# Graph layer with GRU update, routing, three attentions and feed-forward

A Trainium2 kernel in raw Bass, and a series of changes to it. Each change is traced through the code, then its result is given.

The kernel runs one graph layer over 1250 nodes: edge messages, a GRU update, layer norms, a small router, three eight-head attentions and a feed-forward block. Most products are formed from high and low fp16 halves: pe accumulates high×high and the two cross products in PSUM, act evacuates the high half, and dve subtracts to get the low half. Attention finds each query's maximum in a first scoring pass, feeds it back as extra operand rows, exponentiates on act, and normalises on dve. SBUF pages and PSUM banks are reused by hand through the whole kernel. Every engine has its own instruction stream, and counted semaphores such as `f_mm`, `f_act`, `t_ev`, `ln_out` and `m_sh` order all hand-overs.

## The inputs

The reference program's inputs, by name, type and shape:

~~~text
x: float32 [1250, 512]
src: int32 [20000]
dst: int32 [20000]
edge_attr_128: float32 [20000, 128]
L0_gnn_W1: float32 [512, 640]
L0_gnn_b1: float32 [512]
L0_gnn_W2: float32 [512, 512]
L0_gnn_b2: float32 [512]
L0_gnn_W_ih: float32 [1536, 512]
L0_gnn_W_hh: float32 [1536, 512]
L0_gnn_b_ih: float32 [1536]
L0_gnn_b_hh: float32 [1536]
L0_gnn_gamma: float32 [512]
L0_gnn_beta: float32 [512]
L0_gnn_run_mean: float32 [512]
L0_gnn_run_var: float32 [512]
L0_ffn_router_w1: float32 [128, 512]
L0_ffn_router_b1: float32 [128]
L0_ffn_router_w2: float32 [8, 128]
L0_ffn_router_b2: float32 [8]
L0_ffn_norm_s_w: float32 [512]
L0_ffn_norm_s_b: float32 [512]
L0_ffn_norm_t_w: float32 [512]
L0_ffn_norm_t_b: float32 [512]
L0_ffn_sp_in_w: float32 [4, 1536, 512]
L0_ffn_sp_in_b: float32 [4, 1536]
L0_ffn_sp_out_w: float32 [4, 512, 512]
L0_ffn_sp_out_b: float32 [4, 512]
L0_ffn_tq_w: float32 [4, 512, 512]
L0_ffn_tq_b: float32 [4, 512]
L0_ffn_tk_w: float32 [4, 512, 512]
L0_ffn_tk_b: float32 [4, 512]
L0_ffn_tv_w: float32 [4, 512, 512]
L0_ffn_tv_b: float32 [4, 512]
L0_ffn_tp_w: float32 [4, 512, 512]
L0_ffn_tp_b: float32 [4, 512]
L0_ffn_cross_in_w: float32 [1536, 512]
L0_ffn_cross_in_b: float32 [1536]
L0_ffn_cross_out_w: float32 [512, 512]
L0_ffn_cross_out_b: float32 [512]
L0_ffn_norm_mlp_w: float32 [512]
L0_ffn_norm_mlp_b: float32 [512]
L0_ffn_mlp_w1: float32 [2048, 512]
L0_ffn_mlp_b1: float32 [2048]
L0_ffn_mlp_w2: float32 [512, 2048]
L0_ffn_mlp_b2: float32 [512]
~~~

## The kernel

This version passes the check below. Parts that the changes do not touch are left out, as marked.

~~~python
from contextlib import ExitStack
import numpy as np
import concourse.bass as bass
from concourse import mybir
F32 = mybir.dt.float32
F16 = mybir.dt.float16
I32 = mybir.dt.int32
U32 = mybir.dt.uint32
ALU = mybir.AluOpType
ACT = mybir.ActivationFunctionType
AX = mybir.AxisListType
N = 1250
E = 20000
D = 512
ED = 128
P = 125
NT = N // P
ET = E // P
GE = 4
NG = ET // GE
GW = GE * P
KD = D // 128
H = 8
HD = D // H
FF = 4 * D
CH = [(0, 500), (500, 500), (1000, 250)]
PB = 2 * P
NC = len(CH)
SG = 64.0
SF = 16.0
EPS = 1e-5
QK_SCALE = HD ** -0.5
MASKED = -60000.0
MASK_GAIN = 2048.0
R32, R16 = 3, 5
AHEAD = 3
PAGE = 5160
EXPERTS = 4
VEC = {}
# ... lines 40 to 43 left out
NV = sum(n for _, n in VEC.values())
ROW = {"b1": 0, "b2": 1, "cv": 2, "cout": 3, "m2": 4}
def program(nc, a, out):
    ctx = ExitStack()
    with ctx:
        def sb(name, shape, dt):
            return ctx.enter_context(nc.sbuf_tensor(name, shape, dt))
        def sem(name):
            return ctx.enter_context(nc.semaphore(name))
        bank = [ctx.enter_context(nc.psum_tensor(f"bank{i}", [128, 512], F32)) for i in range(8)]
# ... lines 54 to 60 left out
        t32 = scratch[:, 0:1536].rearrange("p (c n) -> p c n", c=NC)
        rowst = scratch[:, 1536:2560].rearrange("p (c n) -> p c n", c=2)
        eah = scratch[:, 0:500].bitcast(F16).rearrange("p (c n) -> p c n", c=2)
        eal = scratch[:, 500:1000].bitcast(F16).rearrange("p (c n) -> p c n", c=2)
        ident = sb("ident", [128, 128], F32)
        gain16 = sb("gain16", [128, 128], F16)
        negdiag = sb("negdiag", [NT, NT], F32)
        ones32 = sb("ones32", [P, 1], F32)
        ones16 = sb("ones16", [P, 1], F16)
        blockdiag = sb("blockdiag", [NT, NT, P], F16)
        turns = sb("turns", [128, 1250], F32)
        srcs = turns[0:P, 512:512 + ET].bitcast(I32)
        dstf = turns[0:P, 672:672 + ET]
# ... lines 74 to 97 left out
        def vcol(name, i=0, n=1):
            at = VEC[name][0] + i
            return vec[:, bass.ds(at, n)]
        def rows(p):
            return page[p][0:P, 0:NT * D].rearrange("p (t d) -> p t d", t=NT)
        def cols(p):
            return page[p][:, 0:KD * N].rearrange("p (k n) -> p k n", k=KD)
        def split(p):
            return page[p][:, 0:KD * N].bitcast(F16).rearrange("p (s k n) -> p s k n", s=2, k=KD)
        def exps32(x, v, w):
            at = v % R32 * 500
            return page[x["p"]][0:P, at:at + w]
        def exps16(x, v, w, part):
            at = R32 * 500 + (2 * (v % R16) + part) * 250
            return page[x["p"]][0:P, at:at + 250].bitcast(F16)[:, 0:w]
        def values(x):
            return page[x["v"]][0:P, 0:NT * H * 129 // 2].bitcast(F16)
        def hidden(s, m, i, n0, w):
            return pages[:, 2 * s * PAGE:2 * s * PAGE + 8 * N].bitcast(F16)[:, bass.ds((4 * m + i) * N + n0, w)]
# ... lines 117 to 133 left out
        proj_d = nc.dram_tensor("proj_d", (N, D), F32, kind="Internal").ap()
        x1_d = nc.dram_tensor("x1_d", (P, NT * D), F32, kind="Internal").ap()
        xl_d = nc.dram_tensor("xl_d", (P, NT * D), F32, kind="Internal").ap()
        xt_d = nc.dram_tensor("xt_d", (128, KD * N), F32, kind="Internal").ap()
        win_d = nc.dram_tensor("win_d", (NG, 4), I32, kind="Internal").ap()
        in_ld = sem("in_ld")
        x_ld = sem("x_ld")
        pool_c = sem("pool_c")
        dve_c = sem("dve_c")
        link_s = sem("link_s")
        ln_var = sem("ln_var")
        ln_sd = sem("ln_sd")
        ln_out = sem("ln_out")
        ln_tile = sem("ln_tile")
        f_mm = sem("f_mm")
        f_act = sem("f_act")
        f_lo = sem("f_lo")
        t_mm = sem("t_mm")
        t_ev = sem("t_ev")
        v_hi = sem("v_hi")
# ... lines 154 to 204 left out
        o_bc = sem("o_bc")
        o_norm = sem("o_norm")
        o_hi = sem("o_hi")
        o_ev = sem("o_ev")
        o_st = sem("o_st")
        y_st = sem("y_st")
        co_stats = sem("co_stats")
        F_TILES, T_TILES, LOWS = {}, {}, {}
        g = l = t = 0
        for name, kind, tiles, low in [
                ("hT", "F", KD * NC, 1), ("P", "T", NT, 0), ("aggT", "F", KD * NC, 1), ("M", "F", KD * NC, 1),
                ("r", "F", KD * NC, 0), ("z", "F", KD * NC, 0), ("n", "F", KD * NC, 0), ("x1", "T", NT, 0),
                ("xn", "F", KD * NC, 1), ("xt", "F", KD * NC, 1),
# ... lines 218 to 232 left out
        def since(v, units, ring):
            return ring if v >= ring else v + units - max(w for w in range(units) if w % ring == v)
        def f_read(name):
            return F_TILES[name][1] + NC
        def f_split(name):
            return LOWS[name][1] + NC
        def t_read(name):
            return T_TILES[name][1] + 2
        UNITS = [("w1a", "w1T", None, 0, 0, KD, SG, "P"), ("w1b", "w1T", None, D, 0, 1, SG, "aggT"),
# ... lines 242 to 254 left out
        UNIT = {u[0]: i for i, u in enumerate(UNITS)}
        SLOT = {u[0]: i % 4 for i, u in enumerate(UNITS)}
        BEFORE = {u[0]: UNITS[i - 4][7] if i >= 4 else None for i, u in enumerate(UNITS)}
# ... lines 258 to 260 left out
        def slot(name):
            i = SLOT[name]
            return slots[:, i] if i < 4 else extra[:, i - 4]
        CHUNKS = [(i, k) for i, u in enumerate(UNITS) for k in range(u[5])]
        SPLIT_AT = {}
        for n, (i, k) in enumerate(CHUNKS):
            SPLIT_AT[UNITS[i][0]] = n + 1
        FIRST_AFTER_EDGES = CHUNKS.index((UNIT["hhr"], 0))
        ATT = [dict(n="s", q=7, k=3, ring=2, v=6, o=4, p=1, causal=False),
# ... lines 270 to 286 left out
        def maximum_units(causal):
            if causal:
                return [[(t, k0, min(w, (t + 1) * P - k0), 0, (t + 1) * P - k0 <= w)]
                        for t in range(NT) for k0, w in CH if k0 < (t + 1) * P]
            return ([[(t, k0, w, 0, False)] for t in range(NT) for k0, w in CH[0:2]]
                    + [[(t + r, CH[2][0], PB, r * PB, False) for r in range(2)] for t in range(0, NT, 2)])
# ... lines 293 to 304 left out
        ATT_END = [dict(u=x["u0"] + len(x["units"]) * H, a=x["a0"] + len(x["maxima"]) * H, b=x["b0"] + NC * H)
                   for x in ATT]
        E_BANKS = (0, 1, 6, 7)
        S_BANKS, M_BANKS, O_BANKS = (0, 1, 7), (2, 5), (3, 4)
        def due(x, u, after, head, before):
            nu = len(x["units"])
            for e, c in sorted(x["ends"].items()):
                if e + after == u:
                    yield head, c
                elif e + after - nu == u and before:
                    yield before, c
        def head_loop(engine, body):
            body((0, 0, 0), None, (1, 0, 1))
            with engine.Fori(0, H // 2 - 1) as i:
                body((2 * i + 1, i, 1), (2 * i, i, 0), (2 * i + 2, i + 1, 0))
                body((2 * i + 2, i + 1, 0), (2 * i + 1, i, 1), (2 * i + 3, i + 1, 1))
            body((H - 1, H // 2 - 1, 1), (H - 2, H // 2 - 1, 0), None)
        def tail(x, steps):
            nu = len(x["units"])
            for u in range(nu, nu + 6):
                for after, step in steps:
                    for hd, c in due(x, u, after, (H - 1, H // 2 - 1, 1), None):
                        step(hd, c)
        def operands(x, par):
            return [page[x["ring"]][:, 0:KD * N].bitcast(F16)[:, (4 * par + j) * N:(4 * par + j + 1) * N]
                    for j in range(4)]
# ... lines 331 to 356 left out
                def part(src, hi_lo):
                    return page[src][64 * par:64 * par + 64, 0:KD * N].bitcast(F16)[:, bass.ds(i * N + hi_lo * KD * N, N)]
# ... lines 359 to 370 left out
                def head(hd, before, after):
                    if after:
                        sp.wait_ge(s_sc, x["u0"] + hd[0] * nu + 1)
                        load_operands(x, *after[1:])
# ... lines 375 to 489 left out
        def _(pe):
            def f_gemm(name, units, start_waits):
                for s, v in start_waits:
                    pe.wait_ge(s, v)
                for u in units:
                    pe.wait_ge(w_split, SPLIT_AT[u[0]])
                g0 = F_TILES[name][0]
                with pe.Fori(0, KD) as i:
                    for c, (n0, w) in enumerate(CH):
                        pe.wait_ge(f_act, g0 + i * NC + c + 1)
                        todo = [(u, xp, s, r, k) for u, xp in units for k in range(KD)
                                for s, r in ((0, 0), (0, 1), (1, 0))]
                        for m, (u, xp, s, r, k) in enumerate(todo):
                            mm = pe.matmul(bank[c][:, 0:w], slot(u)[:, s, k, bass.ds(i * 128, 128)],
                                           split(xp)[:, r, k, n0:n0 + w], start=(m == 0), stop=(m == len(todo) - 1))
                        mm.then_inc(f_mm, 1)
            def f_transpose(name, src, start_waits):
                for s, v in start_waits:
                    pe.wait_ge(s, v)
                g0 = F_TILES[name][0]
                for k in range(KD):
                    for c, (n0, w) in enumerate(CH):
                        pe.wait_ge(f_act, g0 + k * NC + c + 1)
                        for q in range(w // P):
                            mm = pe.transpose(bank[c][:, q * P:(q + 1) * P],
                                              rows(src)[:, n0 // P + q, k * 128:(k + 1) * 128], ident[0:P, 0:P])
                        mm.then_inc(f_mm, 1)
            def t_gemm(name, pairs, start_waits):
                for s, v in start_waits:
                    pe.wait_ge(s, v)
                t0 = T_TILES[name][0]
                with pe.Fori(0, NT // 2) as i:
                    for b in range(2):
                        pe.wait_ge(t_ev, t0 + 2 * i + b + 1)
                        todo = [(x, u, k, s, r) for x, u in pairs for k in range(KD)
                                for s, r in ((0, 0), (0, 1), (1, 0))]
                        for m, (x, u, k, s, r) in enumerate(todo):
                            mm = pe.matmul(bank[3 + b][0:P, :], x(s, k, bass.ds((2 * i + b) * P, P)),
                                           slot(u)[:, r, k, :], start=(m == 0), stop=(m == len(todo) - 1))
                        mm.then_inc(t_mm, 1)
            def of(p):
                return lambda s, k, n: split(p)[:, s, k, n]
# ... lines 532 to 573 left out
            pe.wait_ge(agg_done, 1)
            pe.transpose(bank[7][0:NT, 0:P], cnt[:], ident[0:P, 0:P]).then_inc(c_mt, 1)
            f_transpose("aggT", 5, [])
            pe.wait_ge(f_lo, f_split("aggT"))
# ... lines 578 to 607 left out
            t0 = T_TILES["x1"][0]
            for j in range(NT):
                pe.wait_ge(t_ev, t0 + j + 1)
                for k in range(KD):
                    mm = pe.transpose(bank[3 + j % 2][0:P, k * 128:(k + 1) * 128], cols(2)[:, k, j * P:(j + 1) * P], ident[:])
                mm.then_inc(t_mm, 1)
            for j in range(NT):
                pe.wait_ge(ln_tile, j + 1)
                for k in range(KD):
                    mm = pe.matmul(bank[7][:, k:k + 1], rows(2)[:, j, k * 128:(k + 1) * 128], ones32[:],
                                   start=(j == 0 and k == 0), stop=(j == NT - 1), skip_group_check=True)
            mm.then_inc(r_mm, 1)
            pe.wait_ge(r_act, 1)
            pe.wait_ge(rw_ld, 48)
            for k in range(KD):
                mm = pe.matmul(bank[7][:, 8:9], rw1[:, k, :], rs[:, k:k + 1], start=(k == 0), stop=(k == KD - 1))
            mm.then_inc(r_mm, 1)
            pe.wait_ge(r_act, 2)
            pe.matmul(bank[7][0:1, 16:24], rs[:, 4:5], rw2[:], start=True, stop=True).then_inc(r_mm, 1)
            f_transpose("xn", 3, [(ln_out, 2)])
            f_transpose("xt", 3, [])
            def queries_keys(at, x):
                n = at["n"]
                pe.wait_ge(w_split, SPLIT_AT[n + "k" if n == "c" else n + "q"])
                pe.wait_ge(f_lo, f_split({"s": "xn", "t": "cq", "c": "to"}[n]))
                if n != "c":
                    f_gemm(n + "q", [(n + "q", x)], [])
                f_gemm(n + "k", [(n + "k", x)], [])
            def attention(a, x, source):
# ... lines 637 to 684 left out
                                       stop=(u in x["ends"] and m == len(todo) - 1), skip_group_check=True)
                    mm.then_inc(s_pv, 1)
                def big_loaded(i, par):
                    pe.wait_ge(big_ld[par], 64 * (4 * a + 1) + 64 * i)
                def small_loaded(i, par):
                    pe.wait_ge(small_ld[par], 32 * (4 * a + 1) + 32 * i)
                    pe.wait_ge(m_sh, x["h0"] + 2 * i + par + 1)
                def turn(h, par):
                    pe.wait_ge(m_all, x["h0"] + h + 1)
                    pe.transpose(bank[M_BANKS[0]][0:NT, 0:P], mx[:, par, :], ident[0:P, 0:P]).then_inc(m_t, 1)
                def turn_sums(hd, c):
                    n = x["b0"] + NC * hd[0] + c
                    pe.wait_ge(o_raw, n + 1 + 2)
                    pe.wait_ge(o_norm, n - 1 + 1 + 1)
                    for j in range(CH[c][1] // P):
                        mm = pe.matmul(bank[6][0:P, 504 + j:505 + j],
                                       oraw[HD:HD + 1, (hd[2] * NC + c) % 2, j * P:(j + 1) * P],
                                       ident[HD:HD + 1, HD:HD + 1], start=(j == 0), stop=(j == CH[c][1] // P - 1),
                                       skip_group_check=True)
                    mm.then_inc(o_den, 1)
                def spread(hd, c):
# ... lines 706 to 710 left out
                    mm.then_inc(o_bc, 1)
                def head(hd, before, after):
                    h, _, par = hd
                    for u in range(nu):
# ... lines 715 to 734 left out
                for j in range(NT):
                    pe.wait_ge(t_ev, t0 + j + 1)
                    for k in range(KD):
                        for m, (p, r) in enumerate(((0, 0), (0, 1), (1, 0))):
                            mm = pe.matmul(bank[3 + j % 2][0:P, :], split(source)[:, p, k, j * P:(j + 1) * P],
                                           slot(x["n"] + "v")[:, r, k, :], start=(k == 0 and m == 0),
                                           stop=(k == KD - 1 and m == 2))
                    mm.then_inc(t_mm, 1)
                    for e in x["first"][j]:
                        if e == 0:
# ... lines 745 to 747 left out
                turn(0, 0)
                pe.wait_ge(t_ev, t_read(x["n"] + "v"))
                pe.wait_ge(v_lo, (a + 1) * NT + 1)
                pe.wait_ge(eight, a + 1)
# ... lines 752 to 756 left out
            def attention_over(k):
                return [(o_ev, ATT_END[k]["b"] + 2), (s_exp, ATT_END[k]["u"] + 3), (a_mx, ATT_END[k]["a"] + 2)]
# ... lines 759 to 763 left out
            pe.wait_ge(pool_c, 12)
            attention(1, ATT[1], 5)
            f_gemm("to", [("to", 5)], attention_over(1) + [(w_split, SPLIT_AT["to"])])
            queries_keys(ATT[2], 4)
            attention(2, ATT[2], 4)
            t_gemm("co", [(of(4), "co")], attention_over(2) + [(w_split, SPLIT_AT["co"])])
            f_transpose("h2", 3, [(ln_out, 3)])
            for i in range(4):
                f_gemm(f"up{i}", [(f"up{i}", 6)], [(f_lo, f_split("h2")), (w_split, SPLIT_AT[f"up{i}"])])
            t_gemm("down", [(lambda s, k, n, i=i: wide[s][:, 4 * i + k, n], f"down{i}") for i in range(4)],
                   [(f_lo, f_split("up3")), (w_split, SPLIT_AT["down3"])])
        @block.scalar
        def _(act):
            def f_tile(name, i, c, w, t_dst, hi_dst, func, scale, bias):
                g, lw = F_TILES[name][0] + i * NC + c, LOWS[name][0] + i * NC + c
                act.wait_ge(f_mm, g + 1)
                act.wait_ge(f_lo, lw + 1)
                act.activation(t_dst, bank[c][:, 0:w], func, bias=bias, scale=scale)
                act.activation(hi_dst, bank[c][:, 0:w], func, bias=bias, scale=scale).then_inc(f_act, 1)
            def f_evac(name, dst, scale, bias, func=ACT.Identity):
                with act.Fori(0, KD) as i:
                    for c, (n0, w) in enumerate(CH):
                        f_tile(name, i, c, w, t32[:, c, 0:w], dst(0, i, n0, w), func, scale, bias(i))
            def page_of(p):
                return lambda s, i, n0, w: page[p][:, 0:KD * N].bitcast(F16)[:, bass.ds(i * N + s * KD * N + n0, w)]
            def layer_norm_sd(k):
                act.wait_ge(ln_var, k)
                act.activation(rstd[:], rstd[:], ACT.Sqrt).then_inc(ln_sd, 1)
            def vecs(name):
                return lambda i: vcol(name, i)
            for j in range(NT):
                act.dma_start(rows(1)[:, j, :], a["x"][j * P:(j + 1) * P, :]).then_inc(x_ld, 16)
            act.wait_ge(ln_var, 1)
            act.activation(bns[:, 0, :], bns[:, 0, :], ACT.Sqrt)
# ... lines 798 to 801 left out
            def attributes(n0, s):
                act.wait_ge(ea_ld[s], 16 * ((n0 - s) // 2 + 1) if isinstance(n0, int) else n0[1])
                n0 = n0 if isinstance(n0, int) else n0[0]
                if not isinstance(n0, int) or n0:
                    act.wait_ge(e_mm, n0 * GE)
                act.activation(eah[:, s, :], eas[:, s, :], ACT.Copy).then_inc(ea_hi, 1)
            def relus(n0, s):
                behind = act.value_load(win[:, bass.ds(n0 * 4 + 3, 1)], min_val=NT, max_val=NG * NT + NT)
                act.wait_ge(s_mm, behind)
                for q in range(GE):
                    n = n0 * GE + q
                    act.wait_ge(e_sum, n + 1 + 2 * GE)
                    act.activation(relu[:, s * GE + q, 0, :], esum[:, q % 2, :], ACT.Relu).then_inc(e_hi, 1)
# ... lines 815 to 826 left out
            for gate, p, b in (("r", 6, 0), ("z", 7, KD)):
                with act.Fori(0, KD) as i:
                    for c, (n0, w) in enumerate(CH):
                        act.wait_ge(f_mm, F_TILES[gate][0] + i * NC + c + 1)
                        act.activation(page[p][:, bass.ds(i * N + n0, w)], bank[c][:, 0:w], ACT.Sigmoid,
                                       bias=bsum[:, bass.ds(i + b, 1)], scale=1.0 / SG).then_inc(f_act, 1)
            with act.Fori(0, KD) as i:
                for c, (n0, w) in enumerate(CH):
                    act.wait_ge(n_hr, i * NC + c + 1)
                    act.activation(page[4][:, bass.ds(i * N + n0, w)], t32[:, c, 0:w], ACT.Tanh,
                                   bias=vcol("b_ih", i + 2 * KD), scale=1.0 / SG).then_inc(f_act, 1)
            act.wait_ge(t_ev, t_read("x1"))
            act.dma_start(x1_d, page[1][0:P, 0:NT * D]).then_inc(sp_io, 16)
            layer_norm_sd(2)
            layer_norm_sd(3)
            act.wait_ge(ln_tile, NT)
            act.dma_start(xl_d, page[2][0:P, 0:NT * D]).then_inc(sp_io, 16)
            act.wait_ge(r_mm, 1)
            act.activation(rs[:, 0:KD], bank[7][:, 0:KD], ACT.Copy, scale=1.0 / N).then_inc(r_act, 1)
            act.wait_ge(r_mm, 2)
            act.activation(rs[:, 4:5], bank[7][:, 8:9], ACT.Gelu, bias=vcol("rb1")).then_inc(r_act, 1)
            for name, hi, w_, b_ in (("xn", 4, "ns_w", "ns_b"), ("xt", 5, "nt_w", "nt_b")):
# ... lines 849 to 854 left out
            def value_highs(x, a):
                t0 = T_TILES[x["n"] + "v"][0]
                with act.Fori(0, NT // 2) as i:
                    for b in range(2):
                        act.wait_ge(t_ev, t0 + 2 * i + b + 1 + 2)
                        act.activation(
                            values(x)[:, bass.ds((2 * i + b) * H * 129, H * 129)].rearrange(
                                "p (h c) -> p h c", h=H)[:, :, 0:HD],
                            rowst[0:P, b, :].rearrange("p (h c) -> p h c", h=H), ACT.Copy).then_inc(v_hi, 1)
            def exponentials(x):
                nu = len(x["units"])
                def exps(h, par, u):
                    n, v = x["u0"] + h * nu + u, par * nu + u
                    w = sum(piece[2] for piece in x["units"][u][1])
                    b = bank[S_BANKS[v % 3]]
                    act.wait_ge(s_sc, n + 1)
                    act.wait_ge(s_plo, n - since(v, 2 * nu, R32) + 1 + R32)
                    act.activation(exps32(x, v, w), b[0:P, 0:w], ACT.Exp, scale=QK_SCALE)
                    act.wait_ge(s_pv, n - since(v, 2 * nu, R16) + 1 + R16)
                    act.activation(exps16(x, v, w, 0), b[0:P, 0:w], ACT.Exp, scale=QK_SCALE).then_inc(s_exp, 1)
                def shifts(h, par):
                    act.wait_ge(m_t, x["h0"] + h + 1)
                    for t in range(NT):
                        last = act.activation(operands(x, par)[3][HD:HD + NT, t * P:(t + 1) * P], bank[M_BANKS[0]][0:NT, 0:P],
                                              ACT.Copy, scale=negdiag[:, t:t + 1])
                    last.then_inc(m_sh, 1)
                def outputs(hd, c):
                    n, at = x["b0"] + NC * hd[0] + c, (hd[2] * NC + c) % 2
                    u = [e for e in x["ends"] if x["ends"][e] == c][0]
                    act.wait_ge(s_pv, x["u0"] + hd[0] * nu + u + 1 + R16)
                    act.wait_ge(o_norm, n - 2 + 1 + 1)
                    act.activation(oraw[:, at, 0:CH[c][1]], bank[O_BANKS[at]][0:HD + 1, 0:CH[c][1]],
                                   ACT.Copy).then_inc(o_raw, 1)
                def output_high(hd, c):
                    n, (n0, w) = x["b0"] + NC * hd[0] + c, CH[c]
                    at = slice(64 * hd[2], 64 * hd[2] + 64)
                    act.wait_ge(o_norm, n + 1 + 1)
                    act.activation(page[x["o"]][at, 0:KD * N].bitcast(F16)[:, bass.ds(hd[1] * N + n0, w)],
                                   onorm[at, 0:w], ACT.Copy).then_inc(o_hi, 1)
                def head(hd, before, after):
                    for u in range(nu):
                        if u + 2 < nu:
                            exps(hd[0], hd[2], u + 2)
                        elif after:
                            exps(after[0], after[2], u + 2 - nu)
                        for one in due(x, u, 0, hd, before):
                            outputs(*one)
                        for one in due(x, u, 4, hd, before):
                            output_high(*one)
                        if after and u == nu - 5:
                            shifts(after[0], after[2])
                shifts(0, 0)
                for u in range(2):
                    exps(0, 0, u)
                head_loop(act, head)
                tail(x, [(4, output_high)])
            x = ATT[0]
            act.wait_ge(eb_ld, 32)
# ... lines 913 to 949 left out
        def _(dve):
            class Chain:
                start, k = 0, 0
            chain = Chain()
            def link(ins):
                chain.k += 1
                ins.then_inc(link_s, 1)
                dve.wait_ge(link_s, chain.start + chain.k)
            def row_stats(j, src):
                return dve.bn_stats(stats[:, j, :], rows(src)[:, j, :])
            def layer_norm(k, src, dst, have_stats=False, tile_out=None):
                if not have_stats:
                    for j in range(NT):
                        last = row_stats(j, src)
                    link(last)
                for j in range(NT):
                    last = dve.bn_aggr(mv[:, j, :], stats[:, j, :])
                link(last)
                dve.tensor_scalar(rstd[:], mv[:, :, 1], EPS, None, ALU.add).then_inc(ln_var, 1)
                dve.wait_ge(ln_sd, k)
                link(dve.reciprocal(rstd[:], rstd[:]))
                for j in range(NT):
                    last = dve.tensor_scalar(rows(dst)[:, j, :], rows(src)[:, j, :], mv[:, j, 0:1], rstd[:, j:j + 1],
                                             ALU.subtract, ALU.mult)
                    if tile_out:
                        last.then_inc(ln_tile, 1)
                        tile_out(j)
                if tile_out:
                    dve.wait_ge(ln_tile, NT)
                else:
                    last.then_inc(ln_out, 1)
                    dve.wait_ge(ln_out, k - 1 if k > 1 else k)
            def low(name, i, c, w, t_src, hi_src, lo_dst):
                dve.wait_ge(f_act, F_TILES[name][0] + i * NC + c + 1 + NC)
                dve.tensor_tensor(lo_dst, t_src, hi_src, ALU.subtract).then_inc(f_lo, 1)
            def page_of(p):
                return lambda s, i, n0, w: page[p][:, 0:KD * N].bitcast(F16)[:, bass.ds(i * N + s * KD * N + n0, w)]
            def f_lows(name, dst):
                with dve.Fori(0, KD) as i:
                    for c, (n0, w) in enumerate(CH):
                        low(name, i, c, w, t32[:, c, 0:w], dst(0, i, n0, w), dst(1, i, n0, w))
            dve.memset(ones16[:], 1.0)
            dve.memset(ones32[:], 1.0)
            dve.memset(rows(5), 0.0)
            dve.memset(lg[:], -3e38)
            link(dve.memset(cnt[:], 0.0))
            dve.wait_ge(pool_c, 8)
            dve.tensor_scalar(negdiag[:], ident[0:NT, 0:NT], -QK_SCALE, None, ALU.mult)
            dve.tensor_scalar(gain16[:], ident[:], MASK_GAIN, None, ALU.mult).then_inc(dve_c, 1)
            dve.wait_ge(in_ld, 64)
            dve.tensor_tensor(bsum[:, 0:8], vec[:, VEC["b_ih"][0]:VEC["b_ih"][0] + 8],
                              vec[:, VEC["b_hh"][0]:VEC["b_hh"][0] + 8], ALU.add)
            dve.tensor_scalar(bsum[:, 8:12], vec[:, VEC["b_hh"][0] + 8:VEC["b_hh"][0] + 12], SG, None, ALU.mult)
            v0 = VEC["gamma"][0]
# ... lines 1004 to 1031 left out
            with dve.Fori(0, NT // 2) as i:
                for b in range(2):
                    dve.wait_ge(t_mm, t0 + 2 * i + b + 1)
                    dve.wait_ge(p_st[b], 16 * i + 16)
                    dve.scalar_tensor_tensor(out=rowst[0:P, b, :], in0=bank[3 + b][0:P, :], scalar=1.0 / SG,
                                             in1=rowb[:], op0=ALU.mult, op1=ALU.add).then_inc(t_ev, 1)
            def tiles(n0, s, gath_done):
                def relu_low(q):
                    dve.wait_ge(e_hi, n0 * GE + q + 1 + 2)
                    dve.scalar_tensor_tensor(out=relu[:, s * GE + q, 1, :], in0=esum[:, q % 2, :], scalar=0.0,
                                             in1=relu[:, s * GE + q, 0, :], op0=ALU.max,
                                             op1=ALU.subtract).then_inc(e_lo, 1)
# ... lines 1044 to 1054 left out
            def windows(n0):
                first, end, number = (dve.value_load(win[:, bass.ds(n0 * 4 + c, 1)], min_val=lo, max_val=hi)
                                      for c, lo, hi in ((0, 0, NT - 1), (1, 1, NT), (2, 1, NG * NT + NT)))
                with dve.Fori(first, end) as j:
# ... lines 1059 to 1062 left out
                    dve.tensor_tensor(cnt[:, bass.ds(j, 1)], cnt[:, bass.ds(j, 1)], bank[5][0:P, 0:1],
                                      ALU.add).then_inc(s_add, 1)
            dve.wait_ge(win_io, 32)
            tiles(0, 0, 16)
# ... lines 1067 to 1073 left out
            windows(NG - 1)
            dve.memset(stats[:], 0.0).then_inc(agg_done, 1)
            f_lows("aggT", page_of(4))
            dve.wait_ge(c_mt, 1)
# ... lines 1078 to 1089 left out
            link(dve.tensor_tensor(bns[:, 1, :], vec[:, v0 + 4:v0 + 8], bns[:, 1, :], ALU.subtract))
            def new_front(i, c, n0, w):
                dve.wait_ge(f_mm, F_TILES["n"][0] + i * NC + c + 1)
                r = page[6][:, bass.ds(i * N + n0, w)]
                link(dve.scalar_tensor_tensor(out=t32[:, c, 0:w], in0=bank[5 + c][:, 0:w],
                                              scalar=bsum[:, bass.ds(i + 8, 1)], in1=r, op0=ALU.add, op1=ALU.mult))
                dve.tensor_tensor(t32[:, c, 0:w], t32[:, c, 0:w], bank[c][:, 0:w], ALU.add).then_inc(n_hr, 1)
            def new_back(i):
                n, h, d, z = (page[p][:, bass.ds(i * N, N)] for p in (4, 2, 6, 7))
                dve.wait_ge(f_act, F_TILES["n"][0] + (i + 1) * NC + NC)
                link(dve.tensor_tensor(d, h, n, ALU.subtract))
                link(dve.tensor_tensor(d, d, z, ALU.mult))
                link(dve.tensor_tensor(d, d, n, ALU.add))
                link(dve.tensor_scalar(d, d, bns[:, 0, bass.ds(i, 1)], bns[:, 1, bass.ds(i, 1)], ALU.mult, ALU.add))
                dve.tensor_tensor(h, h, d, ALU.add).then_inc(n_new, 1)
            base = chain.start + chain.k
            links = NC + 4
            dve.wait_ge(f_act, f_read("z"))
            for c, (n0, w) in enumerate(CH):
                new_front(0, c, n0, w)
            base += NC
            with dve.Fori(0, KD - 1) as i:
                chain.start, chain.k = base + i * links, 0
                for c, (n0, w) in enumerate(CH):
                    new_front(i + 1, c, n0, w)
                new_back(i)
                assert chain.k == links
            chain.start, chain.k = base + (KD - 1) * links, 0
            new_back(KD - 1)
            t0 = T_TILES["x1"][0]
            for j in range(NT + 1):
                if j < NT:
                    dve.wait_ge(t_mm, t0 + j + 1)
                    dve.tensor_tensor(rows(1)[:, j, :], rows(1)[:, j, :], bank[3 + j % 2][0:P, :], ALU.add).then_inc(t_ev, 1)
                if j:
                    dve.wait_ge(t_ev, t0 + j + 2)
                    last = row_stats(j - 1, 1)
            link(last)
            def next_stats(j):
                if j:
                    dve.wait_ge(ln_tile, j)
                    row_stats(j - 1, 2)
            layer_norm(2, 1, 2, True, next_stats)
            link(row_stats(NT - 1, 2))
            layer_norm(3, 2, 3, True)
            dve.wait_ge(r_mm, 3)
            link(dve.tensor_tensor(lg[:, 0:8], bank[7][0:1, 16:24], rb2[:], ALU.add))
            dve.tensor_copy(lg[:, 8:12], lg[:, 0:4])
            link(dve.tensor_copy(lg[:, 16:20], lg[:, 4:8]))
            dve.max(lg[:, 24:32], lg[:, 8:16])
            link(dve.max(lg[:, 32:40], lg[:, 16:24]))
# ... lines 1141 to 1147 left out
            def values_out(x, a, maxima):
                t0 = T_TILES[x["n"] + "v"][0]
                dve.wait_ge(row_ld, 16 * (a + 2))
                dve.memset(values(x).rearrange("p (s c) -> p s c", c=129)[:, :, HD:HD + 1], 1.0)
                for par in range(2):
                    last = dve.memset(operands(x, par)[1][HD:HD + NT, :], 1.0 / QK_SCALE)
                last.then_inc(eight, 1)
                for j in range(NT):
                    dve.wait_ge(t_mm, t0 + j + 1)
                    dve.wait_ge(v_lo, a * NT + j - 2 + 1 + 1 if j >= 2 else a * NT + 1)
                    dve.scalar_tensor_tensor(out=rowst[0:P, j % 2, :], in0=bank[3 + j % 2][0:P, :], scalar=1.0 / SF,
                                             in1=rowb[:], op0=ALU.mult, op1=ALU.add).then_inc(t_ev, 1)
                    for e in x["first"][j]:
                        maxima(0, 0, e)
                    v = values(x)[:, j * H * 129:(j + 1) * H * 129].rearrange("p (h c) -> p h c", h=H)
                    dve.wait_ge(v_hi, a * NT + j + 1)
                    dve.wait_ge(t_ev, t0 + j + 1 + 2)
                    dve.tensor_tensor(v[:, :, HD + 1:2 * HD + 1], rowst[0:P, j % 2, :].rearrange("p (h c) -> p h c", h=H),
                                      v[:, :, 0:HD], ALU.subtract).then_inc(v_lo, 1)
            def attention(x, a):
                units, nu, nm = x["units"], len(x["units"]), len(x["maxima"])
                def prob_low(h, par, u):
                    n, v = x["u0"] + h * nu + u, par * nu + u
                    w = sum(piece[2] for piece in units[u][1])
                    dve.wait_ge(s_exp, n + 1 + 3)
                    dve.tensor_tensor(exps16(x, v, w, 1), exps32(x, v, w), exps16(x, v, w, 0),
                                      ALU.subtract).then_inc(s_plo, 1)
                def maxima(h, par, e):
                    pieces = x["maxima"][e]
                    t, k0, w, _, _ = pieces[0]
                    b = bank[M_BANKS[(par * nm + e) % 2]]
                    dve.wait_ge(a_mm, x["a0"] + h * nm + e + 1)
                    dve.tensor_reduce(mxs[:, par, t:t + len(pieces), k0 // 500],
                                      b[0:P, 0:len(pieces) * w].rearrange("p (a n) -> p a n", a=len(pieces)), AX.X,
                                      ALU.max).then_inc(a_mx, 1)
                def all_maxima(h, par):
                    dve.wait_ge(a_mx, x["a0"] + h * nm + nm + 2)
                    dve.tensor_reduce(mx[:, par, :], mxs[:, par, :, :], AX.X, ALU.max).then_inc(m_all, 1)
                def invert(hd, c):
                    n = x["b0"] + NC * hd[0] + c
                    dve.wait_ge(o_den, n + 1)
                    dve.reciprocal(rinv[:, 0:CH[c][1] // P], bank[6][0:P, 504:504 + CH[c][1] // P]).then_inc(o_rec, 1)
                def normalise(hd, c):
                    n, w = x["b0"] + NC * hd[0] + c, CH[c][1]
                    at = slice(64 * hd[2], 64 * hd[2] + 64)
                    dve.wait_ge(o_bc, n + 1)
                    dve.wait_ge(o_ev, n - 1 + 1 + 2)
                    dve.tensor_tensor(onorm[at, 0:w], bank[6][HD:128, 0:w], oraw[0:HD, (hd[2] * NC + c) % 2, 0:w],
                                      ALU.mult).then_inc(o_norm, 1)
                def output_low(hd, c):
                    n, (n0, w) = x["b0"] + NC * hd[0] + c, CH[c]
                    at = slice(64 * hd[2], 64 * hd[2] + 64)
                    hi, lo = (page[x["o"]][at, 0:KD * N].bitcast(F16)[:, bass.ds(hd[1] * N + (p * KD * N + n0), w)]
                              for p in range(2))
                    dve.wait_ge(o_hi, n + 1)
                    dve.tensor_tensor(lo, onorm[at, 0:w], hi, ALU.subtract).then_inc(o_ev, 1)
                def head(hd, before, after):
                    h, _, par = hd
                    for u in range(nu):
# ... lines 1207 to 1215 left out
                            if u == nu - 6:
                                all_maxima(after[0], after[2])
                        for one in due(x, u, 5, hd, before):
                            output_low(*one)
                        for one in due(x, u, 3, hd, before):
                            normalise(*one)
                link(dve.memset(mxs[:], -3e38))
                values_out(x, a, maxima)
                all_maxima(0, 0)
                prob_low(0, 0, 0)
                head_loop(dve, head)
                tail(x, [(2, invert), (3, normalise), (5, output_low)])
            f_lows("sq", page_of(7))
            f_lows("sk", page_of(3))
            dve.wait_ge(sp_io, 48)
            attention(ATT[0], 0)
# ... lines 1232 to 1238 left out
            with dve.Fori(0, KD) as i:
                for c, (n0, w) in enumerate(CH):
                    dve.wait_ge(f_mm, g0 + i * NC + c + 1)
                    dve.wait_ge(f_lo, l0 + i * NC + c + 1)
                    dve.scalar_tensor_tensor(out=t32[:, c, 0:w], in0=bank[c][:, 0:w], scalar=1.0 / SF,
                                             in1=page[1][:, bass.ds(i * N + n0, w)], op0=ALU.mult,
                                             op1=ALU.add).then_inc(to_sum, 1)
                for c, (n0, w) in enumerate(CH):
                    dve.wait_ge(f_act, g0 + i * NC + c + 1 + NC)
                    dve.scalar_tensor_tensor(out=page_of(4)(1, i, n0, w), in0=t32[:, c, 0:w],
                                             scalar=vtp[:, bass.ds(i + 2 * KD, 1)], in1=page_of(4)(0, i, n0, w),
                                             op0=ALU.add, op1=ALU.subtract).then_inc(f_lo, 1)
            f_lows("ck", page_of(1))
            attention(ATT[2], 2)
            dve.wait_ge(back, 32)
            dve.wait_ge(row_ld, 16 * 5)
            for j in range(NT):
                last = dve.tensor_tensor(rows(5)[:, j, :], rows(5)[:, j, :], rowb[:], ALU.add)
            last.then_inc(y_st, 1)
            dve.wait_ge(y_st, 1)
            t0 = T_TILES["co"][0]
            with dve.Fori(0, NT // 2) as i:
                for b in range(2):
                    dve.wait_ge(t_mm, t0 + 2 * i + b + 1)
                    y = page[5][0:P, bass.ds((2 * i + b) * D, D)]
                    dve.scalar_tensor_tensor(out=y, in0=bank[3 + b][0:P, :], scalar=1.0 / SF, in1=y, op0=ALU.mult,
                                             op1=ALU.add).then_inc(t_ev, 1)
                for b in range(2):
                    dve.wait_ge(t_ev, t0 + 2 * i + b + 1 + 2)
                    last = dve.bn_stats(stats[:].rearrange("p t s -> p (t s)")[:, bass.ds((2 * i + b) * 6, 6)],
                                        page[5][0:P, bass.ds((2 * i + b) * D, D)])
                last.then_inc(co_stats, 1)
            dve.wait_ge(co_stats, NT // 2)
            layer_norm(4, 5, 3, True)
            dve.wait_ge(row_ld, 16 * 6)
            dve.wait_ge(back_x1, 16)
            link(dve.tensor_tensor(page[5][0:P, 0:NT * D], page[5][0:P, 0:NT * D], page[2][0:P, 0:NT * D], ALU.add))
            for k in range(KD):
                for c, (n0, w) in enumerate(CH):
                    low("h2", k, c, w, t32[:, c, 0:w], split(6)[:, 0, k, n0:n0 + w], split(6)[:, 1, k, n0:n0 + w])
            for j in range(NT):
                last = dve.tensor_tensor(rows(5)[:, j, :], rows(5)[:, j, :], rowb[:], ALU.add)
            last.then_inc(xs_done, 1)
            dve.wait_ge(xs_done, 1)
            for m in range(4):
                f_lows(f"up{m}", lambda s, i, n0, w: hidden(s, m, i, n0, w))
            t0 = T_TILES["down"][0]
            with dve.Fori(0, NT // 2) as i:
                for b in range(2):
                    dve.wait_ge(t_mm, t0 + 2 * i + b + 1)
                    y = page[5][0:P, bass.ds((2 * i + b) * D, D)]
                    dve.scalar_tensor_tensor(out=y, in0=bank[3 + b][0:P, :], scalar=1.0 / SF, in1=y, op0=ALU.mult,
                                             op1=ALU.add).then_inc(t_ev, 1)
def kernel(**inputs):
    import concourse.bacc as bacc
# ... lines 1294 to 1297 left out
    def fm(x):
        return x.reshape(-1, 128).T
    def fm4(x):
        return x.reshape(x.shape[0], -1, 128).transpose(0, 2, 1)
# ... lines 1302 to 1326 left out
    a = {k: nc.dram_tensor("in_" + k, x.shape, mybir.dt.from_np(x.dtype), kind="ExternalInput").ap()
         for k, x in arrays.items()}
    out = nc.dram_tensor("out", (N, D), F32, kind="ExternalOutput").ap()
# ... lines 1330 to 1334 left out
~~~

## The check

Each version is built for the chip and then run in the instruction-level simulator with its race detector on. The run must end, and the outputs must be finite and agree with the reference within bounds. A version can fail by a data race (a PSUM bank conflict among them), a semaphore race, a deadlock, NaN or inf, wrong values, a read of memory that it has not written, or a refusal by the build. The simulator fills memory that was never written with NaN and refuses most reads of bytes that still belong to an earlier tile.

## Change 1, to the kernel above

~~~diff
--- before.py
+++ after.py
@@ -767,7 +767,7 @@
             queries_keys(ATT[2], 4)
             attention(2, ATT[2], 4)
             t_gemm("co", [(of(4), "co")], attention_over(2) + [(w_split, SPLIT_AT["co"])])
-            f_transpose("h2", 3, [(ln_out, 3)])
+            f_transpose("h2", 3, [(ln_out, 4)])
             for i in range(4):
                 f_gemm(f"up{i}", [(f"up{i}", 6)], [(f_lo, f_split("h2")), (w_split, SPLIT_AT[f"up{i}"])])
             t_gemm("down", [(lambda s, k, n, i=i: wide[s][:, 4 * i + k, n], f"down{i}") for i in range(4)],
@@ -839,7 +839,7 @@
             act.dma_start(x1_d, page[1][0:P, 0:NT * D]).then_inc(sp_io, 16)
             layer_norm_sd(2)
             layer_norm_sd(3)
-            act.wait_ge(ln_tile, NT)
+            act.wait_ge(ln_out, 2)
             act.dma_start(xl_d, page[2][0:P, 0:NT * D]).then_inc(sp_io, 16)
             act.wait_ge(r_mm, 1)
             act.activation(rs[:, 0:KD], bank[7][:, 0:KD], ACT.Copy, scale=1.0 / N).then_inc(r_act, 1)
~~~

The change raises the ln_out value that f_transpose("h2") waits for from 3 to 4, and makes act wait for ln_out at 2 instead of ln_tile at NT before it stores rows(2) to xl_d. Two things are to be checked: whether all tiles of rows(2) are written when act's new wait is met, and whether the increments of ln_out in layer_norm bring it to 4 for f_transpose("h2").

`layer_norm(2, 1, 2, True, next_stats)` writes `rows(2)` and takes the `tile_out` branch: it raises `ln_tile` ten times and leaves `ln_out` alone. `dve.wait_ge(ln_tile, NT)` closes that call. `layer_norm(3, 2, 3, True)` follows, and its last `tensor_scalar` brings `ln_out` to 2. That call needs only `layer_norm_sd(3)` from act, which stands before the new wait. At count 2 all ten tiles of `rows(2)` are written, so the store to `xl_d` is ordered.

The calls are numbered k = 1 to 4, and k = 2 does not raise `ln_out`. Calls 1, 3 and 4 raise it once each, which makes 3. The line `dve.wait_ge(ln_out, k - 1 if k > 1 else k)` says the same: call 4 waits for 3.

pe now wants 4 before `f_transpose("h2", 3, [(ln_out, 4)])`. After call 4, dve goes on to `low("h2", ...)` and waits for `f_act`. act raises `f_act` for an h2 tile after `f_mm`, and pe raises that `f_mm` behind its own wait. All three engines stand still.

Verdict: it deadlocks.

Result: the version deadlocked.

~~~text
DeadlockException: Deadlock detected!
simulate(): machine quiescent with 17 timeline(s) still parked — deadlock:
  core 0 I-1092: parked on SemWait { wait: SyncWait { sync_type: semaphore, id: 124, ant_name: Some("w_split"), wait_mode: sem_ge_imm, wait_value: Some(106), wait_reg: None }, receive_overhead_ns: 0 }
  core 0 I-1895: parked on SemWait { wait: SyncWait { sync_type: semaphore, id: 109, ant_name: Some("f_mm"), wait_mode: sem_ge_imm, wait_value: Some(216), wait_reg: None }, receive_overhead_ns: 8 }
  core 0 I-22365: parked on SemWait { wait: SyncWait { sync_type: semaphore, id: 107, ant_name: Some("ln_out"), wait_mode: sem_ge_imm, wait_value: Some(4), wait_reg: None }, receive_overhead_ns: 12 }
[cut]
~~~

## Change 2, to the kernel above

This one passes the check and is taken as given; later changes start from it.

~~~diff
--- before.py
+++ after.py
@@ -64,7 +64,6 @@
         eal = scratch[:, 500:1000].bitcast(F16).rearrange("p (c n) -> p c n", c=2)
         ident = sb("ident", [128, 128], F32)
         gain16 = sb("gain16", [128, 128], F16)
-        negdiag = sb("negdiag", [NT, NT], F32)
         ones32 = sb("ones32", [P, 1], F32)
         ones16 = sb("ones16", [P, 1], F16)
         blockdiag = sb("blockdiag", [NT, NT, P], F16)
@@ -688,10 +687,10 @@
                     pe.wait_ge(big_ld[par], 64 * (4 * a + 1) + 64 * i)
                 def small_loaded(i, par):
                     pe.wait_ge(small_ld[par], 32 * (4 * a + 1) + 32 * i)
-                    pe.wait_ge(m_sh, x["h0"] + 2 * i + par + 1)
+                    pe.wait_ge(m_sh, 2 * (x["h0"] + 2 * i + par) + 2)
                 def turn(h, par):
                     pe.wait_ge(m_all, x["h0"] + h + 1)
-                    pe.transpose(bank[M_BANKS[0]][0:NT, 0:P], mx[:, par, :], ident[0:P, 0:P]).then_inc(m_t, 1)
+                    pe.transpose(bank[6][0:NT, 0:P], mx[:, par, :], ident[0:P, 0:P]).then_inc(m_t, 1)
                 def turn_sums(hd, c):
                     n = x["b0"] + NC * hd[0] + c
                     pe.wait_ge(o_raw, n + 1 + 2)
@@ -872,12 +871,6 @@
                     act.activation(exps32(x, v, w), b[0:P, 0:w], ACT.Exp, scale=QK_SCALE)
                     act.wait_ge(s_pv, n - since(v, 2 * nu, R16) + 1 + R16)
                     act.activation(exps16(x, v, w, 0), b[0:P, 0:w], ACT.Exp, scale=QK_SCALE).then_inc(s_exp, 1)
-                def shifts(h, par):
-                    act.wait_ge(m_t, x["h0"] + h + 1)
-                    for t in range(NT):
-                        last = act.activation(operands(x, par)[3][HD:HD + NT, t * P:(t + 1) * P], bank[M_BANKS[0]][0:NT, 0:P],
-                                              ACT.Copy, scale=negdiag[:, t:t + 1])
-                    last.then_inc(m_sh, 1)
                 def outputs(hd, c):
                     n, at = x["b0"] + NC * hd[0] + c, (hd[2] * NC + c) % 2
                     u = [e for e in x["ends"] if x["ends"][e] == c][0]
@@ -901,9 +894,6 @@
                             outputs(*one)
                         for one in due(x, u, 4, hd, before):
                             output_high(*one)
-                        if after and u == nu - 5:
-                            shifts(after[0], after[2])
-                shifts(0, 0)
                 for u in range(2):
                     exps(0, 0, u)
                 head_loop(act, head)
@@ -994,7 +984,6 @@
             dve.memset(lg[:], -3e38)
             link(dve.memset(cnt[:], 0.0))
             dve.wait_ge(pool_c, 8)
-            dve.tensor_scalar(negdiag[:], ident[0:NT, 0:NT], -QK_SCALE, None, ALU.mult)
             dve.tensor_scalar(gain16[:], ident[:], MASK_GAIN, None, ALU.mult).then_inc(dve_c, 1)
             dve.wait_ge(in_ld, 64)
             dve.tensor_tensor(bsum[:, 0:8], vec[:, VEC["b_ih"][0]:VEC["b_ih"][0] + 8],
@@ -1183,6 +1172,13 @@
                 def all_maxima(h, par):
                     dve.wait_ge(a_mx, x["a0"] + h * nm + nm + 2)
                     dve.tensor_reduce(mx[:, par, :], mxs[:, par, :, :], AX.X, ALU.max).then_inc(m_all, 1)
+                def shifts(h, par, half):
+                    t = slice(half * NT // 2, (half + 1) * NT // 2)
+                    dve.wait_ge(m_t, x["h0"] + h + 1)
+                    dve.scalar_tensor_tensor(
+                        out=operands(x, par)[3][HD:HD + NT, :].rearrange("p (a b) -> p a b", a=NT)[:, t, :],
+                        in0=bank[6][0:NT, 0:P].unsqueeze(1).to_broadcast([NT, NT // 2, P]), scalar=-QK_SCALE,
+                        in1=blockdiag[:, t, :], op0=ALU.mult, op1=ALU.mult).then_inc(m_sh, 1)
                 def invert(hd, c):
                     n = x["b0"] + NC * hd[0] + c
                     dve.wait_ge(o_den, n + 1)
@@ -1219,9 +1215,13 @@
                             output_low(*one)
                         for one in due(x, u, 3, hd, before):
                             normalise(*one)
+                        if after and u in (nu - 5, nu - 4):
+                            shifts(after[0], after[2], u - (nu - 5))
                 link(dve.memset(mxs[:], -3e38))
                 values_out(x, a, maxima)
                 all_maxima(0, 0)
+                for half in range(2):
+                    shifts(0, 0, half)
                 prob_low(0, 0, 0)
                 head_loop(dve, head)
                 tail(x, [(2, invert), (3, normalise), (5, output_low)])
~~~

## Change 3, on top of change 2

~~~diff
--- before.py
+++ after.py
@@ -623,7 +623,7 @@
             mm.then_inc(r_mm, 1)
             pe.wait_ge(r_act, 2)
             pe.matmul(bank[7][0:1, 16:24], rs[:, 4:5], rw2[:], start=True, stop=True).then_inc(r_mm, 1)
-            f_transpose("xn", 3, [(ln_out, 2)])
+            f_transpose("xn", 3, [(ln_out, 3)])
             f_transpose("xt", 3, [])
             def queries_keys(at, x):
                 n = at["n"]
~~~

The change raises the ln_out value that pe waits for before f_transpose("xn") from 2 to 3. Two things are to be checked: whether ln_out can reach 3 without work that itself depends on the xn transposes, and whether rows(3) is completely written by layer_norm(3, 2, 3, True) when the transposes read it.

`ln_out` is raised in the branch of `layer_norm` without `tile_out`. The call with k = 2 passes `next_stats` and raises `ln_tile` instead. Call 1 gives 1, `layer_norm(3, 2, 3, True)` gives 2, and the third count comes from `layer_norm(4, 5, 3, True)`.

On dve, call 4 stands behind `f_lows("sq", page_of(7))`, all attentions and the co tiles. `f_lows("sq", ...)` waits for a cumulative `f_act` count that includes the xn tiles. act raises `f_act` for a tile after that tile's `f_mm`, and in its loop over `"xn"` and `"xt"` it needs the first xn count. pe raises that `f_mm` inside `f_transpose("xn", ...)`, behind the new wait for 3. So pe waits for dve's call 4, dve waits for act, and act waits for pe.

The data are not at issue. The last `tensor_scalar` of call 3 completes `rows(3)` as it raises `ln_out` to 2, which is the state the transposes need. Call 4 also has destination 3, so count 3 belongs to a later content of that page. pe never reaches the transposes.

Verdict: it deadlocks.

Result: the version deadlocked.

~~~text
DeadlockException: Deadlock detected!
simulate(): machine quiescent with 29 timeline(s) still parked — deadlock:
  core 0 I-1521: parked on SemWait { wait: SyncWait { sync_type: semaphore, id: 119, ant_name: Some("w_ld1"), wait_mode: sem_ge_imm, wait_value: Some(192), wait_reg: None }, receive_overhead_ns: 35 }
  core 0 I-1523: parked on DeviceAcquire { device: Engine { engine: Pool, component: WAIT_STAGE }, role: OTHER, parts: DeviceParts { mask: 65535, mode: 0 } }
  core 0 I-1525: parked on DeviceAcquire { device: Engine { engine: Pool, component: WAIT_STAGE }, role: OTHER, parts: DeviceParts { mask: 65535, mode: 0 } }
  core 0 I-1527: parked on DeviceAcquire { device: Engine { engine: Pool, component: WAIT_STAGE }, role: OTHER, parts: DeviceParts { mask: 65535, mode: 0 } }
[cut]
~~~

## Change 4, on top of change 2

~~~diff
--- before.py
+++ after.py
@@ -838,7 +838,7 @@
             act.dma_start(x1_d, page[1][0:P, 0:NT * D]).then_inc(sp_io, 16)
             layer_norm_sd(2)
             layer_norm_sd(3)
-            act.wait_ge(ln_tile, NT)
+            act.wait_ge(ln_out, 2)
             act.dma_start(xl_d, page[2][0:P, 0:NT * D]).then_inc(sp_io, 16)
             act.wait_ge(r_mm, 1)
             act.activation(rs[:, 0:KD], bank[7][:, 0:KD], ACT.Copy, scale=1.0 / N).then_inc(r_act, 1)
~~~

The change makes act wait for ln_out at 2 instead of ln_tile at NT before it starts the store of page[2] to xl_d. Two things are to be checked: whether ln_out reaches 2 without needing anything that act issues after this wait, and whether every tile of rows(2) is written, and not yet overwritten, when the store reads it.

`ln_out` reaches 2 with the last `tensor_scalar` of `layer_norm(3, 2, 3, True)`: call 1 gave the first count, and call 2 takes the `tile_out` branch. Call 3 needs one thing from act, the `ln_sd` count of `layer_norm_sd(3)`, and that line stands before the new wait. Of what act issues later, the two `r_act` activations are needed by pe for the router and so by dve at `dve.wait_ge(r_mm, 3)`, and the store is needed by dve at `dve.wait_ge(sp_io, 48)`; both lines follow call 3. No circle forms.

`rows(2)` is written tile by tile in call 2, each write raising `ln_tile`. dve passes `dve.wait_ge(ln_tile, NT)` before call 3 starts, so all ten writes have completed when `ln_out` becomes 2.

Call 3 reads `rows(2)` and writes `rows(3)`, and pe's column sums only read it. `ATT[0]` has `ring=2`, so `values_out` overwrites parts of page 2 through `operands`. That stands behind `dve.wait_ge(sp_io, 48)`, and the store still adds its 16 to `sp_io`. The store reads the complete second norm.

Verdict: it passes the check.

Result: the version passed the check.
